# A change to a kernel

A Trainium2 kernel in raw Bass. Each change is traced through the code before it is run; then its result is given, and at the end why.

## The inputs

The reference program's inputs, by name, type and shape:

~~~text
x: float32 [16, 256, 512]
cond_2048: float32 [16, 512]
pos_BxS: int32 [16, 256]
mask_1x1xSxS_ff0: float32 [1, 1, 256, 256]
L0_cond_Wqkv: float32 [1536, 512]
L0_cond_q_bias: float32 [512]
L0_cond_v_bias: float32 [512]
L0_cond_scale_mul_log: float32 [1, 16, 1, 1]
L0_cond_Wproj: float32 [512, 512]
L0_cond_bproj: float32 [512]
L0_cond_Wada: float32 [3072, 512]
L0_cond_bada: float32 [3072]
L0_cond_Wfc1: float32 [2048, 512]
L0_cond_bfc1: float32 [2048]
L0_cond_Wfc2: float32 [512, 2048]
L0_cond_bfc2: float32 [512]
L1_cond_ln1_w: float32 [512]
L1_cond_ln1_tw: float32 [512, 512]
L1_cond_ln2_w: float32 [512]
L1_cond_ln2_tw: float32 [512, 512]
L1_cond_Wq: float32 [512, 512]
L1_cond_Wk: float32 [64, 512]
L1_cond_Wv: float32 [64, 512]
L1_cond_Wo: float32 [512, 512]
L1_cond_Wg: float32 [2048, 512]
L1_cond_Wu: float32 [2048, 512]
L1_cond_Wd: float32 [512, 2048]
~~~

## The kernel

This version passes the check below. Parts that the changes do not touch are left out, as marked.

~~~python
from contextlib import ExitStack, contextmanager
import numpy as np
import concourse.bass as bass
from concourse import mybir
F32 = mybir.dt.float32
F32R = mybir.dt.float32r
I32 = mybir.dt.int32
ACT = mybir.ActivationFunctionType
ALU = mybir.AluOpType
AX = mybir.AxisListType.X
P = 128
B, L, C = 16, 256, 512
CC = C // P
TB = L // P
H0, D0 = 16, C // 16
# ... lines 16 to 20 left out
TWO_PI_HI = 6.28125
TWO_PI_MID = 0.0019350051879882812
TWO_PI_LO = float(2 * np.pi - TWO_PI_HI - TWO_PI_MID)
# ... lines 24 to 33 left out
class At:
    def __init__(self, half, par):
        self.half, self.par = half + par // 2 if par // 2 else half, par % 2
# ... lines 37 to 40 left out
    def count(self, per, k):
        return self.half * (2 * per) + (self.par * per + k)
    def value(self):
        return self.half * 2 + self.par
    def first(self):
        return isinstance(self.half, int) and self.value() == 0
    def live(self, n=B):
        return not isinstance(self.half, int) or 0 <= self.value() < n
# ... lines 49 to 56 stand in the diff
    eng.matmul(out, stat[0], mov[1], start=False, stop=False)
    return eng.matmul(out, stat[1], mov[0], start=False, stop=last)
class ChunkWeights:
# ... lines 60 to 64 left out
        key, first, last = self.order[n]
# ... lines 66 to 70 left out
    def round(self, act, n):
        tile, cols, _ = self.columns(n)
        act.wait_ge(self.loaded[n], 16)
        act.activation(tile.high[:, cols], tile.raw[:, cols], ACT.Copy).then_inc(self.high_ready, 1)
    def rest(self, dve, n):
        tile, cols, _ = self.columns(n)
        dve.wait_ge(self.high_ready, n + 1)
        dve.tensor_tensor(tile.low[:, cols], tile.raw[:, cols], tile.high[:, cols].bitcast(F32), ALU.subtract).then_inc(self.low_ready, 1)
    def piece(self, key, chunk):
        return next(n for n, (k, first, last) in enumerate(self.order) if k == key and first <= chunk < last)
    def wait_for(self, eng, key, chunk):
        eng.wait_ge(self.low_ready, self.piece(key, chunk) + 1)
class SplitTile:
    def __init__(self, nc, ctx, name, chunks, width):
        self.chunks, self.width = chunks, width
        self.high = ctx.enter_context(nc.sbuf_tensor(name + "_high", [P, chunks * width], F32R))
        at = -(-nc.sbuf_base // 32) * 32
        self.low = ctx.enter_context(nc.sbuf_tensor(name + "_low", [P, chunks * width], F32R))
        self.raw = nc.alloc_sbuf_tensor_at(name + "_raw", [P, chunks * width], F32, offset=at)
    def parts(self, pattern, **sizes):
        return [t[:, :].rearrange(pattern, **sizes) for t in (self.high, self.low)]
def attention_l0(nc, io, scratch, mods):
    with ExitStack() as ctx:
        def sb(name, shape, dt=F32):
            return ctx.enter_context(nc.sbuf_tensor("a0_" + name, shape, dt))
        def pb(name, shape):
            return ctx.enter_context(nc.psum_tensor("a0_" + name, shape, F32))
        sem = ctx.enter_context(semaphores(nc, "a0"))
        G = 4
        NG = H0 // G
        NP = 2 * G
        wqkv_base = -(-nc.sbuf_base // 32) * 32
        tiles = {"qkv": SplitTile(nc, ctx, "a0_qkv", 3 * CC, C), "proj": SplitTile(nc, ctx, "a0_proj", CC, C)}
# ... lines 104 to 110 stand in the diff
        h32 = sb("h32", [P, CC, L])
# ... lines 112 to 114 left out
        square = sb("square", [P, 2 * C])
        unit_base = -(-nc.sbuf_base // 32) * 32
        unit = sb("unit", [P, 2, NG, 2, TB * G, D0])
        qkT = sb("qkT", [P, NG, 2, L])
        v32 = sb("v32", [P, 2, TB, C])
        prob_base = -(-nc.sbuf_base // 32) * 32
        prob = sb("prob", [P, NP, TB, L])
        pT_base = -(-nc.sbuf_base // 32) * 32
# ... lines 123 to 132 stand in the diff
        sm = sb("sm", [P, 2 * H0])
        minus_half = sb("minus_half", [P, 2 * H0])
# ... lines 135 to 143 left out
        psF = [pb(f"psF{i}", [P, C]) for i in range(4)]
        psS = [pb(f"psS{i}", [P, TB, L]) for i in range(G)]
        consts_loaded, const_ready, half_ready = sem("consts_loaded"), sem("const_ready"), sem("half_ready")
# ... lines 147 to 152 left out
        hT_ready, h32_ready, hh_ready, hl_ready = sem("hT"), sem("h32"), sem("hh"), sem("hl")
# ... lines 154 to 161 left out
        rd_ready, even_ready = sem("rd"), [sem(f"even{j}") for j in range(NP)]
# ... lines 163 to 166 left out
        order = [("qkv", i, i + 2) for i in range(0, 3 * CC, 2)] + [("proj", 0, 2), ("proj", 2, 4)]
# ... lines 168 to 174 stand in the diff
        bada, gam = sb("bada", [B, C]), sb("gam", [B, C])
        homes = [nc.alloc_sbuf_tensor_at(f"a0_section{i}", [P, CC, C], F32, offset=at) for i, at in
# ... lines 177 to 185 stand in the diff
        fold_ready, feat_ready, gam_stored = sem("fold_ready"), sem("feat"), sem("gam_stored")
        angle_step, sines, rope_ready, rope_stored = sem("angle_step"), sem("sines"), sem("rope_ready"), sem("rope_stored")
# ... lines 188 to 193 left out
        def bank_of(use):
            return psF[place(use)[0]]
# ... lines 196 to 201 left out
        def wait_bank(eng, use, b):
            bank, at = place(use)
            uses = F_USES[bank]
            step = b - uses[at][1] if uses[at][1] > 0 else b + (-uses[at][1])
            for back in range(1, 4 * len(uses)):
                name, shift = uses[(at - back) % len(uses)]
                turn = shift + (at - back) // len(uses)
                bb = step + turn if turn >= 0 else step - (-turn)
                if bb.live():
# ... lines 211 to 216 stand in the diff
                def load_front(b):
# ... lines 218 to 220 left out
                def load_back(b):
# ... lines 222 to 226 left out
                    for t in range(TB):
                        wait(sp, y_ready, (b - 1).count(TB, t + 1))
                        sp.dma_start(xres[:, t, :], io["x"][bass.ds(b.value() * L + t * P, P), :]).then_inc(res_loaded[t], 16)
                def store(b, t):
                    wait(sp, y_ready, b.count(TB, t + 1))
                    sp.dma_start(scratch["x1"][bass.ds(b.value() * L + t * P, P), :], y[:, t, :]).then_inc(stored[t], 16)
# ... lines 233 to 236 left out
                def load_bada(n):
                    sp.dma_start(bada[:, :], io["bada"][n * C:(n + 1) * C].partition_broadcast(B)).then_inc(bada_loaded, 16)
                def store_gamma(i, n):
                    sp.wait_ge(feat_ready, i + 1)
                    sp.dma_start(scratch["gamma"][:, n * C:(n + 1) * C], gam[:, :]).then_inc(gam_stored, 16)
                for dst, src in [(cond[:, :, :], io["condT"]), (fold[:, :], io["fold"]), (bada_feat[:, :, :], io["badaF"]),
                                 (lnw[:, :, :], io["lnwF"]), (ident[:, :], io["ident"])]:
                    sp.dma_start(dst, src).then_inc(early_loaded, 16)
# ... lines 245 to 266 left out
                def body(b):
# ... lines 268 to 275 stand in the diff
                    if b.value() == B - 1:
# ... lines 277 to 282 stand in the diff
                            store(b - 1, t)
                over_batches(body)
# ... lines 285 to 291 stand in the diff
                pool.memset(minus_half[:, :], -0.5).then_inc(half_ready, 1)
                pool.wait_ge(half_ready, 1)
                def layer_norm(b, t):
                    wait(pool, var_ready, b.count(TB, t + 1))
                    pool.tensor_tensor(rstd[:, t:t + 1], var[:, t:t + 1], minus_half[:, 0:1], ALU.pow).then_inc(rstd_ready, 1)
                def norms(b, t):
                    wait(pool, norm_ready, b.count(TB, t + 1))
                    pool.tensor_tensor(norm[:, t, :], norm[:, t, :], minus_half[:, :], ALU.pow).then_inc(pow_ready, 1)
                def make_unit(b, t):
# ... lines 301 to 308 left out
                def even(b, h):
                    wait(pool, rd_ready, b.count(H0, h + 1))
                    p = prob[:, h % NP, :, :]
                    pool.tensor_tensor(p, p, rd[:, h % NP, :].unsqueeze(2).to_broadcast([P, TB, L]), ALU.mult)\
                        .then_inc(even_ready[h % NP], 1)
                def residual(b, t):
                    wait(pool, y_bias, b.count(TB, t + 1))
                    pool.wait_ge(gamma_loaded[b.par], b.half * 16 + 16)
# ... lines 317 to 320 left out
                def body(b):
# ... lines 322 to 324 left out
                    ahead = (b + 2).live()
# ... lines 326 to 348 left out
                    if front:
                        even(b + 1, 0)
# ... lines 351 to 357 stand in the diff
                    if b.first():
                        act.wait_ge(feat_ready, 2)
                    wait(act, hT_ready, b.count(2, pair + 1))
                    wait(act, hl_ready, (b - 1).count(2, 2))
                    for i in range(2):
                        c = 2 * pair + i
                        act.activation(h32[:, c, :], bank_of(f"hT{pair}")[:, i * L:(i + 1) * L], ACT.Identity,
                                       bias=mod[:, b.value(), 1, c:c + 1], scale=mod[:, b.value(), 0, c:c + 1]).then_inc(h32_ready, 1)
                    act.wait_ge(h32_ready, b.count(CC, 2 * pair + 2))
# ... lines 367 to 369 left out
                    act.activation(hh[:, 2 * pair:2 * pair + 2, :], h32[:, 2 * pair:2 * pair + 2, :], ACT.Copy).then_inc(hh_ready, 1)
                def take_k(b, t):
                    wait(act, k_ready, b.count(TB, t + 1))
                    wait(act, unit_ready[t], (b - 1).count(1, 1))
                    act.activation(qk[:, t, C:2 * C], bank_of(f"k{t}")[:, :], ACT.Copy).then_inc(k_taken[t], 1)
                def squares(b, t):
                    wait(act, q_taken, b.count(TB, t + 1))
                    wait(act, k_taken[t], b.count(1, 1))
                    wait(act, ss_ready, b.count(TB, t))
                    act.activation(square[:, :], qk[:, t, :], ACT.Square).then_inc(sq_ready, 1)
                def take_heads(b, g):
                    wait(act, t_ready, b.count(NG, g + 1))
                    wait(act, s_ready, (b - 1).count(NG, g + 1))
                    act.activation(qkT[:, g, :, :], bank_of(f"t{g}")[:, :].rearrange("p (i l) -> p i l", i=2), ACT.Copy)\
                       .then_inc(t_taken[g], 1)
                def softmax(b, h):
                    wait(act, max_ready, b.count(H0, h + 1))
# ... lines 387 to 391 left out
                def take_probs(b, h):
                    wait(act, p_ready, b.count(H0, h + 1))
                    wait(act, pv_ready, b.count(NG, h // G))
                    act.activation(pT[:, h % G, :, :].rearrange("p k l -> p (k l)"), bank_of(f"p{h}")[:, :], ACT.Copy)\
# ... lines 396 to 416 stand in the diff
                    front = (b + 1).live()
                    ahead = (b + 2).live()
# ... lines 419 to 433 left out
                    if now:
                        softmax(b, 5)
# ... lines 436 to 446 stand in the diff
                        softmax(b, 7)
# ... lines 448 to 451 left out
                    if front:
                        take_k(b + 1, 1)
# ... lines 454 to 468 stand in the diff
                    if ahead:
                        modulate(b + 2, 0)
# ... lines 471 to 483 left out
                    if front:
# ... lines 485 to 492 stand in the diff
                pe.wait_ge(silu_ready, 1)
                def section_product(i):
                    x = cond if isinstance(SECTIONS[i], str) else silu
# ... lines 496 to 506 stand in the diff
                def section_fold(i):
# ... lines 508 to 514 stand in the diff
                        for c in range(CC):
                            last = pe.matmul(ps[:, c * B:(c + 1) * B], rows[:, i % 2, c * P:(c + 1) * P], fold[:, :], start=True, stop=True)
                        last.then_inc(fold_ready, 1)
                def transposes_h(b, pair):
# ... lines 519 to 521 left out
                    for i in range(2):
                        for t in range(TB):
                            c = 2 * pair + i
                            last = pe.transpose(bank_of(use)[:, i * L + t * P:i * L + (t + 1) * P], xn[:, t, c * P:(c + 1) * P],
# ... lines 526 to 536 stand in the diff
                def project_q(b, t):
                    project(b, t, f"q{t}", 0, q_ready)
                def project_k(b, t):
                    project(b, t, f"k{t}", 1, k_ready)
                def project_v(b, t):
                    project(b, t, f"v{t}", 2, v_ready)
# ... lines 543 to 552 left out
                def scores(b, g):
# ... lines 554 to 560 stand in the diff
                            last = pe.matmul(psS[j][:, qc, :], qkT[row, g, 0, qc * P:(qc + 1) * P], qkT[row, g, 1, :],
                                             start=True, stop=True)
                    last.then_inc(s_ready, 1)
# ... lines 564 to 569 stand in the diff
                            last = pe.transpose(bank_of(use)[:, kc * L + qc * P:kc * L + (qc + 1) * P],
# ... lines 571 to 582 left out
                def project_out(b, t):
# ... lines 584 to 588 left out
                    for g in range(NG):
# ... lines 590 to 597 stand in the diff
                    front = (b + 1).live()
                    ahead = (b + 2).live()
# ... lines 600 to 628 left out
                    if now:
                        transposes_p(b, 6)
# ... lines 631 to 638 stand in the diff
                        transposes_h(b + 2, 0)
                    if now:
                        transposes_p(b, 8)
                        values(b, 1)
# ... lines 643 to 653 stand in the diff
                        project_out(b - 1, 0)
                    if b.value() == B:
# ... lines 656 to 680 left out
                    if ahead:
# ... lines 682 to 688 stand in the diff
                    dve.wait_ge(consts_loaded, CONSTS)
                    dve.tensor_scalar(sm[:, 0:H0], sm[:, 0:H0], float(np.log(np.float32(100.0))), None, ALU.min)\
                       .then_inc(const_ready, 1)
                    dve.memset(sm[:, H0:2 * H0], 1.0).then_inc(const_ready, 1)
# ... lines 693 to 703 stand in the diff
                        ins = dve.tensor_tensor(gam[:, :], ps[0:B, :], bada[:, :], ALU.add)
                    elif isinstance(n, str):
                        at = int(n == "tw2")
# ... lines 707 to 713 left out
                    ins.then_inc(feat_ready, 1)
# ... lines 715 to 720 left out
                def angles():
                    dve.wait_ge(angles_loaded, 32)
                    chain(dve.tensor_copy(posf[:, :], pos[:, :]))
                    chain(dve.tensor_tensor(ang[:, :, :], posf[:, :].unsqueeze(2).to_broadcast([P, NT, HALF]),
# ... lines 725 to 734 stand in the diff
                    dve.wait_ge(sines, 2)
# ... lines 736 to 741 stand in the diff
                    x = xin[:, b.par, t, :]
# ... lines 743 to 749 left out
                def normalise(b, t):
                    wait(dve, hT_ready, (b - 1).count(2, 2))
                    dve.wait_ge(rstd_ready, b.count(TB, t + 1))
                    dve.tensor_scalar(xn[:, t, :], xin[:, b.par, t, :], mv[:, t, 0:1], rstd[:, t:t + 1], ALU.subtract, ALU.mult)\
                       .then_inc(xn_ready, 1)
                def low_h(b, pair):
                    dve.wait_ge(hh_ready, b.count(2, pair + 1))
                    two = slice(2 * pair, 2 * pair + 2)
                    dve.tensor_tensor(hl[:, two, :], h32[:, two, :], hh[:, two, :].bitcast(F32), ALU.subtract).then_inc(hl_ready, 1)
                def take_q(b, t):
                    dve.wait_ge(q_ready, b.count(TB, t + 1))
                    wait(dve, unit_ready[t], (b - 1).count(1, 1))
                    dve.tensor_tensor(qk[:, t, 0:C], bank_of(f"q{t}")[:, :], qbias[:, :], ALU.add).then_inc(q_taken, 1)
                def take_k(b, t):
                    dve.wait_ge(k_ready, b.count(TB, t + 1))
                    wait(dve, unit_ready[t], (b - 1).count(1, 1))
                    dve.tensor_copy(qk[:, t, C:2 * C], bank_of(f"k{t}")[:, :]).then_inc(k_taken[t], 1)
                def take_v(b, t):
                    dve.wait_ge(v_ready, b.count(TB, t + 1))
                    wait(dve, pv_ready, (b - 2).count(NG, NG))
                    dve.tensor_tensor(v32[:, b.par, t, :], bank_of(f"v{t}")[:, :], vbias[:, :], ALU.add).then_inc(v_taken, 1)
                def square_sums(b, t):
                    dve.wait_ge(sq_ready, b.count(TB, t + 1))
                    wait(dve, norm_ready, (b - 1).count(TB, t + 1))
                    dve.tensor_reduce(ss[:, t, :], square[:, :].rearrange("p (h d) -> p h d", d=D0), AX, ALU.add).then_inc(ss_ready, 1)
# ... lines 775 to 777 left out
                def inverses(b, t):
                    dve.wait_ge(pow_ready, b.count(TB, t + 1))
                    wait(dve, unit_ready[t], (b - 1).count(1, 1))
                    dve.tensor_tensor(inv[:, t, :], norm[:, t, :], sm[:, :], ALU.mult).then_inc(inv_ready, 1)
                def make_unit(b, t):
# ... lines 783 to 790 left out
                def score_max(b, h):
                    dve.wait_ge(s_ready, b.count(NG, h // G + 1))
                    wait(dve, p_ready, b.count(H0, h - NP + 1))
# ... lines 794 to 798 left out
                def denominators(b, pair):
                    h = 2 * pair
                    dve.wait_ge(exp_ready, b.count(H0, h + 2))
# ... lines 802 to 805 left out
                def even(b, h):
                    dve.wait_ge(rd_ready, b.count(H0, h + 1))
                    p = prob[:, h % NP, :, :]
                    dve.tensor_tensor(p, p, rd[:, h % NP, :].unsqueeze(2).to_broadcast([P, TB, L]), ALU.mult)\
                       .then_inc(even_ready[h % NP], 1)
                def take_probs(b, h):
                    dve.wait_ge(p_ready, b.count(H0, h + 1))
                    wait(dve, pv_ready, b.count(NG, h // G))
                    dve.tensor_copy(pT[:, h % G, :, :].rearrange("p k l -> p (k l)"), bank_of(f"p{h}")[:, :]).then_inc(pT_ready[h % G], 1)
                def output_low(b, g):
                    dve.wait_ge(oTh_ready, b.count(NG, g + 1))
                    dve.tensor_tensor(oTl[:, b.par, g, :], bank_of(f"o{g}")[:, 0:L], oTh[:, b.par, g, :].bitcast(F32), ALU.subtract)\
                       .then_inc(oTl_ready, 1)
# ... lines 819 to 846 stand in the diff
                    if b.value() == B:
                        take_rows(3)
# ... lines 849 to 854 left out
                    if back:
# ... lines 856 to 863 stand in the diff
                        score_max(b, 5)
# ... lines 865 to 871 left out
                    if b.value() == B:
                        by_feature(3)
                        take_rows(5)
# ... lines 875 to 883 stand in the diff
                        normalise(b + 2, 0)
                    if front:
                        square_sums(b + 1, 0)
# ... lines 887 to 892 stand in the diff
                        score_max(b, 10)
# ... lines 894 to 906 left out
                        denominators(b, 5)
# ... lines 908 to 915 stand in the diff
                    if now:
                        output_low(b, 1)
                        score_max(b, 12)
                        score_max(b, 13)
# ... lines 920 to 929 stand in the diff
                    if back:
# ... lines 931 to 944 left out
                    if now:
                        denominators(b, 7)
# ... lines 947 to 954 stand in the diff
    with ExitStack() as ctx:
        def sb(name, shape, dt=F32):
            return ctx.enter_context(nc.sbuf_tensor("m0_" + name, shape, dt))
# ... lines 958 to 963 left out
        NB = B // 2
# ... lines 965 to 989 left out
        consts_loaded, const_ready = sem("consts_loaded"), sem("const_ready")
# ... lines 991 to 995 left out
        hT_ready, h32_ready, hh_ready, hl_ready = sem("hT"), sem("h32"), sem("hh"), sem("hl")
# ... lines 997 to 1001 left out
        weights = ChunkWeights(sem, "w", tiles, {"up": io["Wfc1T"], "down": io["Wfc2T"]}, order)
        EARLY = 3
# ... lines 1004 to 1012 left out
        with nc.Block() as block:
            @block.sync
            def _(sp):
# ... lines 1016 to 1028 left out
                def store(b, t):
                    wait(sp, y_ready, b.count(TT, t + 1))
                    sp.dma_start(scratch["x2"][bass.ds((b.value() * TT + t) * P, P), :], y[:, t, :]).then_inc(stored[t], 16)
# ... lines 1032 to 1073 left out
            def _(act):
# ... lines 1075 to 1084 left out
                def modulate(b, c):
# ... lines 1086 to 1151 left out
            def _(dve):
# ... lines 1153 to 1163 left out
                def normalise(b, t):
                    wait(dve, hT_ready, (b - 1).count(CC, CC))
                    dve.wait_ge(rstd_ready, b.count(1, 1))
                    dve.tensor_scalar(xn[:, t, :], xin[:, t, :], mv[:, t, 0:1], rstd[:, t:t + 1], ALU.subtract, ALU.mult)\
                       .then_inc(xn_ready, 1)
                def low_h(b, c):
                    dve.wait_ge(hh_ready, b.count(CC, c + 1))
                    dve.tensor_tensor(hl[:, c, :], h32[:, c % 2, :], hh[:, c, :].bitcast(F32), ALU.subtract).then_inc(hl_ready, 1)
# ... lines 1172 to 1206 left out
def attention_l1(nc, io, scratch, mods):
    with ExitStack() as ctx:
        def sb(name, shape, dt=F32):
            return ctx.enter_context(nc.sbuf_tensor("a1_" + name, shape, dt))
# ... lines 1211 to 1213 left out
        G = 2
        NG = H1 // G
# ... lines 1216 to 1218 left out
        HALF = D1 // 2
        SCALE = float(D1) ** -0.5
        tiles = {"qkv": SplitTile(nc, ctx, "a1_qkv", 2 * CC, NA), "out": SplitTile(nc, ctx, "a1_out", CC, C)}
        W = tiles["qkv"].parts("p (i k n) -> p i k n", i=2, k=CC)
# ... lines 1223 to 1226 left out
        rope = sb("rope", [P, 2, TB, 2, HALF])
# ... lines 1228 to 1249 left out
        psF = [pb(f"psF{i}", [P, C]) for i in range(6)]
        psS = [pb(f"psS{i}", [P, TB, L]) for i in range(G)]
        consts_loaded, const_ready = sem("consts_loaded"), sem("const_ready")
# ... lines 1253 to 1258 left out
        hT_ready, h32_ready, hh_ready, hl_ready = sem("hT"), sem("h32"), sem("hh"), sem("hl")
# ... lines 1260 to 1274 left out
        def bank_of(use):
            return psF[place(use)[0]]
# ... lines 1277 to 1294 left out
        weights = ChunkWeights(sem, "w", tiles, {"qkv": io["Wqkv1T"], "out": io["WoT"]}, order)
# ... lines 1296 to 1617 left out
                def normalise(b, t):
                    wait(dve, hT_ready, (b - 1).count(2, 2))
                    dve.wait_ge(rstd_ready, b.count(TB, t + 1))
                    dve.tensor_scalar(xn[:, t, :], xin[:, b.par, t, :], rstd[:, t:t + 1], None, ALU.mult).then_inc(xn_ready, 1)
                def low_h(b, pair):
                    dve.wait_ge(hh_ready, b.count(2, pair + 1))
                    two = slice(2 * pair, 2 * pair + 2)
                    dve.tensor_tensor(hl[:, two, :], h32[:, two, :], hh[:, two, :].bitcast(F32), ALU.subtract).then_inc(hl_ready, 1)
# ... lines 1626 to 1729 left out
def mlp_l1(nc, io, scratch, mods):
    with ExitStack() as ctx:
        def sb(name, shape, dt=F32):
            return ctx.enter_context(nc.sbuf_tensor(f"m1_{name}", shape, dt))
# ... lines 1734 to 1740 left out
        NB = B // 2
        NV = 2 * NB
# ... lines 1743 to 1766 left out
        consts_loaded, const_ready = sem("consts_loaded"), sem("const_ready")
# ... lines 1768 to 1772 left out
        hT_ready, h32_ready, hh_ready, hl_ready = sem("hT"), sem("h32"), sem("hh"), sem("hl")
# ... lines 1774 to 1786 left out
        weights, weights2 = [ChunkWeights(sem, f"w{half}", tiles, {n: io[f"W{names[n]}T{half}"] for n in tiles}, o)
                             for half, o in ((0, order), (1, order2))]
        EARLY = 4
# ... lines 1790 to 1987 left out
                def normalise(b, t):
                    wait(dve, hT_ready, (b - 1).count(CC, CC))
                    dve.wait_ge(rstd_ready, b.count(1, 1))
                    dve.tensor_scalar(xn[:, t, :], xin[:, t, :], rstd[:, t:t + 1], None, ALU.mult).then_inc(xn_ready, 1)
                def low_h(b, c):
                    dve.wait_ge(hh_ready, b.count(CC, c + 1))
                    dve.tensor_tensor(hl[:, b.par, c, :], h32[:, c, :], hh[:, b.par, c, :].bitcast(F32), ALU.subtract)\
                       .then_inc(hl_ready, 1)
# ... lines 1996 to 2037 left out
    scratch = {n: nc.dram_tensor(n, shape, F32, kind="Internal").ap() for n, shape in shapes.items()}
# ... lines 2039 to 2097 left out
~~~

## The check

Each version is built for the chip and then run in the instruction-level simulator with its race detector on. The run must end, and the outputs must be finite and agree with the reference within bounds. A version can fail by a data race, a semaphore race, a deadlock, NaN or inf, wrong values, a read of memory that it has not written, or a refusal by the build. The simulator fills memory that was never written with NaN and refuses most reads of bytes that still belong to an earlier tile.

## Change 1, to the kernel above

~~~diff
--- before.py
+++ after.py
@@ -49,8 +49,8 @@
 def wait(eng, sem, value):
     if not isinstance(value, int) or value > 0:
         eng.wait_ge(sem, value)
-def over_batches(body, n=B):
-    for b in range(-2, n + 1):
+def over_batches(body, n=B, first=-2):
+    for b in range(first, n + 1):
         body(At(b // 2, b % 2))
 def split_products(eng, out, stat, mov, first, last):
     eng.matmul(out, stat[0], mov[0], start=first, stop=False)
@@ -104,7 +104,9 @@
         W = tiles["qkv"].parts("p (s k n) -> p s k n", s=3, k=CC)
         WP = tiles["proj"].parts("p (k n) -> p k n", k=CC)
         xin = sb("xin", [P, 2, TB, C])
+        xres_base = -(-nc.sbuf_base // 32) * 32
         xres = sb("xres", [P, TB, C])
+        y = sb("y", [P, TB, C])
         mod = mods["mod0"][0]
         gamma = sb("gamma", [P, 2, C])
         xn = sb("xn", [P, TB, C])
@@ -123,10 +125,8 @@
         pT = sb("pT", [P, G, TB, L])
         den = sb("den", [P, NP, TB])
         rd = sb("rd", [P, NP, TB])
-        oTh_base = -(-nc.sbuf_base // 32) * 32
         oTh = sb("oTh", [P, 2, NG, L], F32R)
         oTl = sb("oTl", [P, 2, NG, L], F32R)
-        y = sb("y", [P, TB, C])
         mask = sb("mask", [P, TB, L])
         qbias, vbias, pbias = sb("qbias", [P, C]), sb("vbias", [P, C]), sb("pbias", [P, C])
         ident = sb("ident", [P, P])
@@ -168,7 +168,7 @@
         weights = ChunkWeights(sem, "w", tiles, {"qkv": io["WqkvT"], "proj": io["WprojT"]}, order)
         SECTIONS = [SCALE1, SHIFT1, GAMMA1, SCALE2, SHIFT2, GAMMA2, "tw1", "tw2"]
         NM, EARLY = len(SECTIONS), 3
-        PRODUCT_BANK, FOLD_BANK = [0, 1, 0, 0, 1, 0, 2, 3], [2, 3, 1, 2, 3, 1, 0, 1]
+        PRODUCT_BANK, FOLD_BANK = [0, 1, None, 0, 1, 0, 2, 3], [2, 3, None, 2, 3, 1, 0, 1]
         cond, silu = sb("cond", [P, CC, 32]), sb("silu", [P, CC, 32])
         fold, bada_feat, lnw = sb("fold", [P, B]), sb("bada_feat", [P, 4, CC]), sb("lnw", [P, 2, CC])
         rows = sb("rows", [P, 2, C])
@@ -177,9 +177,11 @@
                  enumerate([prob_base, prob_base + 4 * CC * C, pT_base] + [wqkv_base + 4 * CC * C * i for i in range(5)])]
         NT, HALF = B * TB, D1 // 2
         pos, posf, freq = sb("pos", [P, NT], I32), sb("posf", [P, NT]), sb("freq", [P, HALF])
-        ang, turns, half = [nc.alloc_sbuf_tensor_at(f"a0_{n}", [P, NT, HALF], F32, offset=unit_base + 4 * NT * HALF * i)
-                            for i, n in enumerate(("ang", "turns", "half"))]
-        rope = nc.alloc_sbuf_tensor_at("a0_rope", [P, NT, 2, HALF], F32, offset=oTh_base)
+        ang, turns = [nc.alloc_sbuf_tensor_at(f"a0_{n}", [P, NT, HALF], F32, offset=at)
+                            for n, at in (("ang", unit_base + 4 * 2 * NG * TB * G * D0),
+                                          ("turns", unit_base + 4 * (2 * NG * TB * G * D0 + NT * HALF)))]
+        half = turns
+        rope = nc.alloc_sbuf_tensor_at("a0_rope", [P, NT, 2, HALF], F32, offset=xres_base)
         early_loaded, angles_loaded, bada_loaded = sem("early_loaded"), sem("angles_loaded"), sem("bada_loaded")
         section_loaded = [sem(f"section_loaded{i}") for i in range(NM)]
         silu_ready, product_ready, row_ready = sem("silu"), sem("product"), sem("row")
@@ -211,6 +213,8 @@
                     taken, per, k = TAKEN[name]
                     wait(eng, taken, bb.count(per, k))
                     return
+        def section_bank(i):
+            return psF[0][:, :] if i is None else psS[i][:, :, :].rearrange("p t l -> p (t l)")
         with nc.Block() as block:
             @block.sync
             def _(sp):
@@ -268,8 +272,6 @@
                     if (b + 2).live() and (b + 2).value() > 1:
                         load_front(b + 2)
                     if b.first():
-                        sp.wait_ge(rope_ready, 2)
-                        sp.dma_start(scratch["rope"], rope[:, :, :, :].rearrange("p t s f -> p t (s f)")).then_inc(rope_stored, 16)
                         store_gamma(2, GAMMA1)
                         sp.wait_ge(gam_stored, 16)
                         load_bada(GAMMA2)
@@ -277,6 +279,10 @@
                         sp.wait_ge(v_ready, B * TB)
                         for i in range(EARLY, NM):
                             load_section(i)
+                    if (b - 1).first():
+                        sp.wait_ge(rope_ready, 2)
+                        sp.dma_start(scratch["rope"], rope[:, :, :, :].rearrange("p t s f -> p t (s f)")).then_inc(rope_stored, 16)
+                        sp.wait_ge(rope_stored, 16)
                     if (b - 1).live():
                         load_back(b - 1)
                         for t in range(TB):
@@ -285,7 +291,6 @@
                 store_gamma(5, GAMMA2)
                 for t in range(TB):
                     sp.wait_ge(stored[t], 16 * B)
-                sp.wait_ge(rope_stored, 16)
                 sp.wait_ge(gam_stored, 32)
             @block.gpsimd
             def _(pool):
@@ -351,7 +356,21 @@
                         even(b + 1, 1)
                         even(b + 1, 2)
                         even(b + 1, 3)
-                over_batches(body)
+                def opening():
+                    first, second = At(0, 0), At(0, 1)
+                    layer_norm(first, 0)
+                    layer_norm(first, 1)
+                    norms(first, 0)
+                    layer_norm(second, 0)
+                    layer_norm(second, 1)
+                    norms(first, 1)
+                    make_unit(first, 1)
+                    even(first, 0)
+                    even(first, 1)
+                    even(first, 2)
+                    even(first, 3)
+                opening()
+                over_batches(body, first=0)
             @block.scalar
             def _(act):
                 def modulate(b, pair):
@@ -396,21 +415,34 @@
                        .then_inc(pT_ready[h % G], 1)
                 def output_high(b, g):
                     act.wait_ge(pv_ready, b.count(NG, g + 1))
-                    if b.first() and g == 0:
-                        act.wait_ge(rope_stored, 16)
                     wait(act, proj_ready, (b - 2).count(TB, TB))
                     act.activation(oTh[:, b.par, g, :], bank_of(f"o{g}")[:, 0:L], ACT.Copy).then_inc(oTh_ready, 1)
                 act.wait_ge(early_loaded, 80)
                 act.activation(silu[:, :, :], cond[:, :, :], ACT.Silu).then_inc(silu_ready, 1)
-                def starting(b):
-                    if b.value() == -2:
-                        for n in range(4):
-                            weights.round(act, n)
-                        act.wait_ge(const_ready, 2)
-                        act.activation(sm[:, 0:H0], sm[:, 0:H0], ACT.Exp).then_inc(const_ready, 1)
                 def sine(i):
                     act.wait_ge(angle_step, 8)
                     act.activation((rope[:, :, 1, :], half[:, :, :])[i], ang[:, :, :], ACT.Sin, scale=(1.0, 0.5)[i]).then_inc(sines, 1)
+                def opening():
+                    first, second = At(0, 0), At(0, 1)
+                    for pair in range(2):
+                        modulate(first, pair)
+                        weights.round(act, pair)
+                    weights.round(act, 2)
+                    weights.round(act, 3)
+                    act.wait_ge(const_ready, 2)
+                    act.activation(sm[:, 0:H0], sm[:, 0:H0], ACT.Exp).then_inc(const_ready, 1)
+                    take_k(first, 0)
+                    squares(first, 0)
+                    weights.round(act, 4)
+                    take_k(first, 1)
+                    squares(first, 1)
+                    weights.round(act, 5)
+                    modulate(second, 0)
+                    modulate(second, 1)
+                    weights.round(act, 6)
+                    take_heads(first, 0)
+                    weights.round(act, 7)
+                opening()
                 def body(b):
                     back = (b - 1).live()
                     now = b.live()
@@ -436,11 +468,6 @@
                         take_probs(b, 0)
                     if front:
                         squares(b + 1, 0)
-                    if (b + 1).first():
-                        sine(0)
-                        sine(1)
-                        weights.round(act, 4)
-                        weights.round(act, 5)
                     if now:
                         take_probs(b, 1)
                         softmax(b, 6)
@@ -454,15 +481,16 @@
                     if now:
                         take_probs(b, 4)
                         take_probs(b, 5)
+                    if b.first():
+                        sine(0)
+                        sine(1)
+                    if now:
                         softmax(b, 8)
                         softmax(b, 9)
                         softmax(b, 10)
                         softmax(b, 11)
                     if front:
                         squares(b + 1, 1)
-                    if (b + 1).first():
-                        weights.round(act, 6)
-                        weights.round(act, 7)
                     if now:
                         take_heads(b, 3)
                         take_probs(b, 7)
@@ -485,8 +513,7 @@
                         take_heads(b + 1, 0)
                     if now:
                         output_high(b, 2)
-                    starting(b)
-                over_batches(body)
+                over_batches(body, first=0)
             @block.tensor
             def _(pe):
                 pe.wait_ge(early_loaded, 80)
@@ -496,11 +523,13 @@
                     pe.wait_ge(section_loaded[i], 16)
                     if i == EARLY:
                         pe.wait_ge(max_ready, B * H0)
-                    if i in (2, 5):
-                        pe.wait_ge(row_ready, i - 1)
+                    if i == 2:
+                        pe.wait_ge(h32_ready, CC + 2)
+                    if i == 5:
+                        pe.wait_ge(row_ready, 4)
                     if i in (6, 7):
                         pe.wait_ge(feat_ready, i - 2)
-                    ps = psS[PRODUCT_BANK[i]][:, :, :].rearrange("p t l -> p (t l)")
+                    ps = section_bank(PRODUCT_BANK[i])
                     for k in range(CC):
                         last = pe.matmul(ps[32 * k:32 * (k + 1), :], x[:, k, :], homes[i][:, k, :], start=True, stop=True)
                     last.then_inc(product_ready, 1)
@@ -508,7 +537,7 @@
                     pe.wait_ge(row_ready, i + 1)
                     if i == 7:
                         pe.wait_ge(feat_ready, 6)
-                    ps = psS[FOLD_BANK[i]][:, :, :].rearrange("p t l -> p (t l)")
+                    ps = section_bank(FOLD_BANK[i])
                     if SECTIONS[i] in (GAMMA1, GAMMA2):
                         pe.matmul(ps[0:B, :], fold[:, :], rows[:, i % 2, :], start=True, stop=True).then_inc(fold_ready, 1)
                     else:
@@ -526,11 +555,13 @@
                                                 ident[:, :])
                     last.then_inc(hT_ready, 1)
                 def project(b, t, use, section, ready):
-                    if b.first():
-                        weights.wait_for(pe, "qkv", section * CC + CC - 1)
-                    wait(pe, hl_ready, b.count(2, 2))
+                    if not b.first():
+                        pe.wait_ge(hl_ready, b.count(2, 2))
                     wait_bank(pe, use, b)
                     for k in range(CC):
+                        if b.first() and k % 2 == 0:
+                            pe.wait_ge(hl_ready, k // 2 + 1)
+                            weights.wait_for(pe, "qkv", section * CC + k)
                         last = split_products(pe, bank_of(use)[:, :], (hh[:, k, t * P:(t + 1) * P], hl[:, k, t * P:(t + 1) * P]),
                                               [w[:, section, k, :] for w in W], k == 0, k == CC - 1)
                     last.then_inc(ready, 1)
@@ -554,7 +585,7 @@
                     wait(pe, t_taken[g], b.count(1, 1))
                     wait(pe, max_ready, b.count(H0, g * G))
                     if b.first() and g == 0:
-                        pe.wait_ge(feat_ready, EARLY)
+                        pe.wait_ge(feat_ready, 2)
                     for qc in range(TB):
                         for j in range(G):
                             row = slice(j * D0, (j + 1) * D0)
@@ -564,6 +595,8 @@
                 def transposes_p(b, h):
                     use = f"p{h}"
                     wait(pe, even_ready[h % NP], b.count(2, h // NP + 1))
+                    if b.first() and bank_of(f"p{h}") is psF[0]:
+                        pe.wait_ge(feat_ready, EARLY)
                     wait_bank(pe, use, b)
                     for kc in range(TB):
                         for qc in range(TB):
@@ -590,8 +623,6 @@
                         last = split_products(pe, bank_of(use)[:, :], (oTh[:, b.par, g, t * P:(t + 1) * P], oTl[:, b.par, g, t * P:(t + 1) * P]),
                                               [w[:, g, :] for w in WP], g == 0, g == NG - 1)
                     last.then_inc(proj_ready, 1)
-                section_product(0)
-                section_product(1)
                 def body(b):
                     back = (b - 1).live()
                     now = b.live()
@@ -631,8 +662,6 @@
                         transposes_qk(b, 3)
                     if front:
                         project_v(b + 1, 1)
-                    if (b + 1).first():
-                        section_product(2)
                     if now:
                         transposes_p(b, 7)
                     if ahead:
@@ -643,11 +672,6 @@
                         scores(b, 3)
                     if ahead:
                         transposes_h(b + 2, 1)
-                    if (b + 2).first():
-                        section_fold(0)
-                        section_fold(1)
-                    if (b + 1).first():
-                        section_fold(2)
                     if now:
                         transposes_p(b, 9)
                     if back:
@@ -682,7 +706,31 @@
                         project_q(b + 2, 0)
                     if front:
                         scores(b + 1, 1)
-                over_batches(body)
+                def opening():
+                    first, second = At(0, 0), At(0, 1)
+                    section_product(0)
+                    section_product(1)
+                    transposes_h(first, 0)
+                    transposes_h(first, 1)
+                    section_fold(0)
+                    section_fold(1)
+                    project_q(first, 0)
+                    project_k(first, 0)
+                    project_q(first, 1)
+                    project_k(first, 1)
+                    project_v(first, 0)
+                    project_v(first, 1)
+                    transposes_h(second, 0)
+                    transposes_h(second, 1)
+                    transposes_qk(first, 0)
+                    transposes_qk(first, 1)
+                    scores(first, 0)
+                    section_product(2)
+                    project_q(second, 0)
+                    section_fold(2)
+                    scores(first, 1)
+                opening()
+                over_batches(body, first=0)
             @block.vector
             def _(dve):
                 def limit_scales():
@@ -693,11 +741,11 @@
                 def take_rows(i):
                     dve.wait_ge(product_ready, i + 1)
                     wait(dve, fold_ready, i - 1)
-                    dve.tensor_copy(rows[:, i % 2, :], psS[PRODUCT_BANK[i]][:, :, :].rearrange("p t l -> p (t l)")).then_inc(row_ready, 1)
+                    dve.tensor_copy(rows[:, i % 2, :], section_bank(PRODUCT_BANK[i])).then_inc(row_ready, 1)
                 def by_feature(i):
                     n = SECTIONS[i]
                     dve.wait_ge(fold_ready, i + 1)
-                    ps = psS[FOLD_BANK[i]][:, :, :].rearrange("p t l -> p (t l)")
+                    ps = section_bank(FOLD_BANK[i])
                     src = ps[:, 0:CC * B].rearrange("p (c b) -> p b c", b=B)
                     if n in (GAMMA1, GAMMA2):
                         dve.wait_ge(bada_loaded, 16 * (1 + (n == GAMMA2)))
@@ -725,10 +773,11 @@
                                             freq[:, :].unsqueeze(1).to_broadcast([P, NT, HALF]), ALU.mult))
                     chain(dve.tensor_scalar(turns[:, :, :], ang[:, :, :], float(1 / (2 * np.pi)), ROUND, ALU.mult, ALU.add))
                     chain(dve.tensor_scalar(turns[:, :, :], turns[:, :, :], -ROUND, None, ALU.add))
-                def less_turns():
-                    for part in (TWO_PI_HI, TWO_PI_MID, TWO_PI_LO):
+                def less_turns(*parts):
+                    for part in parts:
                         chain(dve.scalar_tensor_tensor(out=ang[:, :, :], in0=turns[:, :, :], scalar=-part,
                                                        in1=ang[:, :, :], op0=ALU.mult, op1=ALU.add))
+                def limit_angles():
                     chain(dve.tensor_scalar(ang[:, :, :], ang[:, :, :], 3.1415925, -3.1415925, ALU.min, ALU.max))
                     assert done == 8, done
                 def cosines():
@@ -736,6 +785,7 @@
                     dve.tensor_tensor(half[:, :, :], half[:, :, :], half[:, :, :], ALU.mult).then_inc(rope_ready, 1)
                     dve.wait_ge(rope_ready, 1)
                     dve.tensor_scalar(rope[:, :, 0, :], half[:, :, :], -2.0, 1.0, ALU.mult, ALU.add).then_inc(rope_ready, 1)
+                    dve.wait_ge(rope_ready, 2)
                 def layer_norm(b, t):
                     dve.wait_ge(x_loaded[b.par], b.half * 16 + 16)
                     wait(dve, mean_ready, b.count(TB, t))
@@ -819,28 +869,53 @@
                 def add_bias(b, t):
                     dve.wait_ge(proj_ready, b.count(TB, t + 1))
                     wait(dve, stored[t], (b - 1).count(16, 16))
+                    if b.first():
+                        dve.wait_ge(rope_stored, 16)
                     dve.tensor_tensor(y[:, t, :], bank_of(f"out{t}")[:, :], pbias[:, :], ALU.add).then_inc(y_bias, 1)
-                angles()
-                dve.wait_ge(early_loaded, 80)
-                take_rows(0)
-                for t in range(TB):
-                    layer_norm(At(0, 0), t)
-                    normalise(At(0, 0), t)
-                take_rows(1)
-                by_feature(0)
-                by_feature(1)
-                def starting(b):
-                    if b.value() == -2:
-                        limit_scales()
-                        for n in range(4):
-                            weights.rest(dve, n)
-                        dve.wait_ge(const_ready, 3)
+                def opening():
+                    first, second = At(0, 0), At(0, 1)
+                    angles()
+                    dve.wait_ge(early_loaded, 80)
+                    take_rows(0)
+                    for t in range(TB):
+                        layer_norm(first, t)
+                        normalise(first, t)
+                    take_rows(1)
+                    by_feature(0)
+                    by_feature(1)
+                    for pair in range(2):
+                        low_h(first, pair)
+                        weights.rest(dve, pair)
+                    weights.rest(dve, 2)
+                    weights.rest(dve, 3)
+                    limit_scales()
+                    take_q(first, 0)
+                    square_sums(first, 0)
+                    take_q(first, 1)
+                    weights.rest(dve, 4)
+                    layer_norm(second, 0)
+                    layer_norm(second, 1)
+                    square_sums(first, 1)
+                    weights.rest(dve, 5)
+                    normalise(second, 0)
+                    normalise(second, 1)
+                    take_v(first, 0)
+                    dve.wait_ge(const_ready, 3)
+                    inverses(first, 0)
+                    make_unit(first, 0)
+                    take_v(first, 1)
+                    low_h(second, 0)
+                    inverses(first, 1)
+                    low_h(second, 1)
+                    weights.rest(dve, 6)
+                    take_rows(2)
+                opening()
                 def body(b):
                     back = (b - 1).live()
                     now = b.live()
                     front = (b + 1).live()
                     ahead = (b + 2).live()
-                    later = ahead and not (b + 2).first()
+                    later = ahead
                     if back:
                         take_probs(b - 1, 12)
                         output_low(b - 1, 2)
@@ -856,8 +931,8 @@
                         take_probs(b - 1, 14)
                     if front:
                         take_q(b + 1, 0)
-                    if (b + 1).first():
-                        less_turns()
+                    if b.first():
+                        by_feature(2)
                     if now:
                         denominators(b, 0)
                         score_max(b, 4)
@@ -875,9 +950,9 @@
                         by_feature(4)
                     if later:
                         layer_norm(b + 2, 1)
-                    if (b + 1).first():
-                        weights.rest(dve, 4)
-                        weights.rest(dve, 5)
+                    if b.first():
+                        weights.rest(dve, 7)
+                        less_turns(TWO_PI_HI, TWO_PI_MID)
                     if now:
                         denominators(b, 2)
                     if later:
@@ -887,6 +962,10 @@
                         take_q(b + 1, 1)
                     if now:
                         output_low(b, 0)
+                    if b.first():
+                        less_turns(TWO_PI_LO)
+                        limit_angles()
+                    if now:
                         denominators(b, 3)
                         score_max(b, 8)
                         score_max(b, 9)
@@ -908,8 +987,7 @@
                     if front:
                         square_sums(b + 1, 1)
                         take_v(b + 1, 1)
-                    if (b + 1).first():
-                        take_rows(2)
+                    if b.first():
                         cosines()
                     if front:
                         make_unit(b + 1, 0)
@@ -920,10 +998,6 @@
                         even(b, 11)
                     if front:
                         inverses(b + 1, 1)
-                    if (b + 1).first():
-                        by_feature(2)
-                        weights.rest(dve, 6)
-                        weights.rest(dve, 7)
                     if now:
                         score_max(b, 14)
                         score_max(b, 15)
@@ -947,8 +1021,7 @@
                         even(b, 15)
                     if ahead:
                         low_h(b + 2, 1)
-                    starting(b)
-                over_batches(body)
+                over_batches(body, first=0)
 def over_blocks(body):
     over_batches(body, B // 2)
 def mlp_l0(nc, io, scratch, mods):
~~~

### Trace

1. Diff inventory, in order.
   - `over_batches` gains `first=-2`.
   - `xres_base` is taken. `y` moves to just behind `xres`, and `oTh_base` goes.
   - Section 2 gets banks `None`/`None`, meaning `psF[0]` through `section_bank`.
   - `ang` and `turns` move to the second half of `unit`. `half = turns`. `rope` moves to `xres_base`.
   - SP: the rope store moves from b=0 to b=1 with a wait. The final `rope_stored` wait goes.
   - Pool, ACT, PE and DVE: `opening()` replaces bodies -2 and -1.
   - ACT: the `rope_stored` wait leaves `output_high`, and the sines move to body 0.
   - PE: section 2 waits `h32_ready >= CC + 2`, `project` waits per k, `scores` waits feat 2, and `transposes_p` waits feat 3 on `psF[0]`.
   - DVE: `less_turns` is split, `cosines` gains a wait, `add_bias` waits for the rope store, and `later = ahead`.

2. Do the overlays fit? `xres` is 2*512*4 = 4096 bytes and `y` is the same, contiguous. `rope` is 32*2*HALF*4. HALF's constant is left out; layer 1 has two heads per group, and if they fill 128 partitions then D1=64, HALF=32 and `rope` is 8192 bytes, exactly `xres` plus `y`. `unit` is 2*4*2*8*32 elements, so one parity is 2048 elements or 8192 bytes. `ang` and `turns` take 4096 each and fill parity 1 exactly.

3. Is `half = turns` read after being overwritten? `sine(1)` writes `half` after `act.wait_ge(angle_step, 8)`. The chain is 4 steps in `angles`, 3 in `less_turns` and 1 in `limit_angles`, so 8 means every read of `turns` is done. The assert `done == 8` holds too.

4. Who writes `unit` parity 1 while the angles live there? The opening builds only batch 0 (parity 0). Batch 1's t=0 comes from DVE `make_unit(b + 1, 0)`, right after `cosines()`. That now ends with `dve.wait_ge(rope_ready, 2)` and began with `dve.wait_ge(sines, 2)`, so ACT's reads of `ang` and DVE's reads of `half` are complete. Pool's t=1 has a left-out wait, named by `inv_ready`; `inverses(b + 1, 1)` is issued after that same wait.

5. Can `xres` or `y` be touched before the rope leaves? The rope is written in body 0. SP at b=1 waits `rope_ready` 2, stores, waits `rope_stored` 16, and only then runs `load_back(0)`. The first `y` writer is `add_bias(0, t)`, with `if b.first(): dve.wait_ge(rope_stored, 16)`. Pool's residual follows `y_bias`. The ACT wait removed from `output_high` guarded `oTh`, which is no longer shared. The final SP wait is covered by the one at b=1.

6. Does the opening run without a cycle? PE does products 0 and 1. DVE does `take_rows(0)`, then norm and normalise using Pool's `rstd`; PE transposes and folds 0 and 1; DVE reaches feat 2; ACT modulates. `project_q(first,0)` waits hl 1 and piece 0, then hl 2 and piece 1. ACT interleaves rounds 0 and 1, and DVE interleaves rests. `project_k` needs low 4, and `rest(3)` comes before any wait on K. `limit_scales` waits `consts_loaded` before `take_q` reads `qbias`. ACT's exp waits const 2, and DVE waits const 3 only later.

7. Middle of the opening. `square_sums(first,0)` needs sq 1, which needs q_taken 1 and ACT's `take_k(first,0)`; both come earlier. `rest(4)` needs high 5, and round 4 follows `squares(first,0)`. `square_sums(first,1)` needs sq 2, which needs q_taken 2; `take_q(first,1)` is earlier. Pool's `layer_norm(second,0)` sits behind `norms(first,0)`, whose sums are done. `project_v(first,0)` needs low 6; `rest(5)` precedes `take_v`.

8. End of the opening. `transposes_qk(first,0)` needs t=0 from DVE and t=1 from Pool after `inverses(first,1)`. Before that inverse DVE needs hh 3, from `transposes_h(second,0)`, which PE issues earlier. `rest(6)` needs high 7, after `modulate(second,1)`. `take_rows(2)` needs product 3, behind `scores(first,0)`, behind t_taken[0]; ACT reaches `take_heads(first,0)` after round 6. `project_q(second,0)` needs hl 4, and `low_h(second,1)` precedes `take_rows(2)`. No cycle appears.

9. Are the section homes released? Homes 0 and 1 lie in `prob`. `softmax` follows scores, which wait feat 2, so both products are past. Home 2 is `pT` (4*2*256*4 = 8192 bytes). Its first writer waits `p_ready`, from a PE transpose issued after product 2, and the Trainium skill's TensorE page states matmuls start and complete in program order. Lowering the scores wait from 3 to 2 therefore leaves `pT` protected.

10. Is `psF[0]` free for section 2? The map `F_USES` is left out. `h32_ready >= 6` releases batch 1's `hT0`; in fact `t_taken[0]`, which PE waited in `scores(first,0)`, follows both modulations on ACT. Within the section, `row_ready` 3 orders DVE's copy before the fold. Afterwards `transposes_p` waits feat 3 for uses in `psF[0]`. Whether t1, q0 or another non-p use falls in bank 0 between them is not visible.

11. Can the feat 3 wait lock? `by_feature(2)` stands in DVE body 0 after `take_q(second,0)` and before `denominators(0,0)`; fold 2 is in PE's opening. No probability transpose is needed before it. `store_gamma(2)` then completes.

12. Can the sines lock? DVE's `limit_angles` follows `output_low(0,0)`, so ACT must run `output_high(0,0)` before `sine(0)`. The old code had `take_probs(5)` directly followed by `softmax(8)`, and DVE's `score_max(8)` comes after `output_low(b,0)`; so `output_high(b,0)` had to lie before that run, hence before the new sine position. `denominators(0,2)` needs exp 6, which is earlier. `cosines` waits on sines that precede `softmax(8)`.

13. `later = ahead` at b=0 handles batch 2, whose load SP issues first in body 0. At b=0 `rest(7)` needs high 8, given by the ACT opening. `over_blocks` keeps the default first=-2. Pool's opening ends with `even(first,0..3)`, which `denominators` in DVE body 0 releases.

14. Weighing. No fault follows from the printed lines. The riskiest new access is section 2 in `psF[0]`, closed in part by `h32_ready >= CC + 2` and the feat 3 wait in `transposes_p`; the left-out bank map keeps some doubt. The rope overlay is closed by the `rope_stored` waits on SP and DVE. The forecast is a pass.

Verdict before the run: it passes the check (chance of passing: 77 in 100).

### Result

The version passed the check. It also gave the right result on a Trainium2 chip.

## Why change 1 passed

A near version failed with a data race:

~~~text
RaceCondition: Single-core race (core 0)
WRITE(a0_unit) without proper synchronization with prior op READ(a0_half_61) which is DVE instruction #150, but this WRITE is only synchronized with DVE instructions through #149.
Prior Instruction I-9497 : DVE TensorScalarPtr wait:S[a0_rope_ready]>=1 out=[dt.float32@a0_rope_62_set:[[2048, 128], [64, 32], [1, 32]]] in=[dt.float32@a0_half_61_set:[[1024, 128], [1, 1024]], -2, 1] op0=AluOpType.mult reverse0=False op1=AluOpType.add reverse1=False apply_transpose=False is_tensor_scalar_addr=False is_scalar_tensor_tensor=False is_tensor_tensor_scan=False negate_second_output=False  update:S[a0_rope_ready]++1
[cut]
~~~

From that version to this one (the hunks that bear on the fault; 7 others are left out):

~~~diff
--- before.py
+++ after.py
@@ -179,7 +178,8 @@
         NT, HALF = B * TB, D1 // 2
         pos, posf, freq = sb("pos", [P, NT], I32), sb("posf", [P, NT]), sb("freq", [P, HALF])
-        ang, turns, half = [nc.alloc_sbuf_tensor_at(f"a0_{n}", [P, NT, HALF], F32, offset=at)
-                            for n, at in (("ang", v32_base + 4 * TB * C), ("turns", unit_base + 4 * 2 * NG * TB * G * D0),
-                                          ("half", unit_base + 4 * (2 * NG * TB * G * D0 + NT * HALF)))]
+        ang, turns = [nc.alloc_sbuf_tensor_at(f"a0_{n}", [P, NT, HALF], F32, offset=at)
+                            for n, at in (("ang", unit_base + 4 * 2 * NG * TB * G * D0),
+                                          ("turns", unit_base + 4 * (2 * NG * TB * G * D0 + NT * HALF)))]
+        half = turns
         rope = nc.alloc_sbuf_tensor_at("a0_rope", [P, NT, 2, HALF], F32, offset=xres_base)
         early_loaded, angles_loaded, bada_loaded = sem("early_loaded"), sem("angles_loaded"), sem("bada_loaded")
@@ -783,4 +786,5 @@
                     dve.wait_ge(rope_ready, 1)
                     dve.tensor_scalar(rope[:, :, 0, :], half[:, :, :], -2.0, 1.0, ALU.mult, ALU.add).then_inc(rope_ready, 1)
+                    dve.wait_ge(rope_ready, 2)
                 def layer_norm(b, t):
                     dve.wait_ge(x_loaded[b.par], b.half * 16 + 16)
~~~

The easiest place to break is the overlay of `half` on `unit`. `ang` and `turns` start at `unit_base + 8192` and take 4096 bytes each, exactly parity 1 of `unit`, and `half = turns`. After `cosines()` DVE calls `make_unit(b + 1, 0)` at b = 0, which writes parity 1 for batch 1.

The near version had `half` at the same address, but its `cosines` ended with the instruction in the message: the `tensor_scalar` that reads `half` with -2.0 and 1.0, waits `a0_rope_ready` >= 1 and raises it to 2. The message puts that read at DVE #150 and the write to `a0_unit` as ordered only through #149. So the write knew of the squaring and not of the last read. The added `dve.wait_ge(rope_ready, 2)` closes this for DVE. The message does not name the writer: likely DVE `make_unit` for t = 0. Pool's t = 1 write rests partly on left-out lines.

The message shows that the write needed to be synchronized with the completion of that read. If the writer is DVE's `make_unit`, as is likely, the race detector does not let program order on DVE order an overwrite after an earlier read; a wait or an explicit drain must. The Trainium skill's VectorE page warns only that a same-engine read after a write is unsafe without a semaphore. Whether the near version would go wrong on the chip was not run. This version gave the right result there.

The other overlay, `rope` on `xres` and `y`, is held by `rope_stored` waits on SP and in `add_bias`.

The trace in hindsight. The forecast was right. Step 4 decided it: it named `make_unit(b + 1, 0)` directly behind `cosines()` and closed the overwrite with `dve.wait_ge(rope_ready, 2)`, the line the near version lacked. The recount agrees: 2048 elements or 8192 bytes per parity, 4 + 3 + 1 = 8 angle steps, `CC + 2` = 6, and waits for 4 and 6 low pieces.

Step 4 on Pool's t = 1 write, step 8 on what `transposes_qk` needs and step 10 on `F_USES` rested on left-out lines. The pass settles step 10's bank doubt for the simulator, and the run on the chip gave the right result. Step 2's guess that `HALF` is 32 is confirmed by the message's patterns, 1024 elements for `half` and 2048 per partition for `rope`.

To carry over. When a temporary is laid over a buffer in raw code, check that the first new writer of those bytes waits for the completion of the temporary's last read, even when both run on DVE, and not just for the step before it.
